# A change to a kernel

A Trainium2 kernel in Tile. Each change is traced through the code before it is run; then its result is given, and at the end why.

## The inputs

From the reference program:

~~~python
kernel_name = 'mk_adj_preln_d2_adj_1024_c7a37e'
def setup_inputs(seed: int = 0):
    np.random.seed(seed)
    _w = jnp.asarray
    def _rec_inputs():
        import jax
        import jax.numpy as jnp
        _gk = jax.random.key(seed)
        x = 7.22e-05 + 1 * jax.random.normal(jax.random.fold_in(_gk, 1), (2708, 1024), jnp.float32)
        _w = (1.0 + jnp.arange(2708, dtype=jnp.float32)) ** -0.5
        _w = _w / _w.mean()
        _pij = jnp.clip(0.0118168 * _w[:, None] * _w[None, :], 0.0, 1.0)
        _a = jax.random.uniform(jax.random.fold_in(_gk, 2), (2708, 2708)) < _pij
        adj = _a.astype(jnp.int32)
        return x, adj
    x, adj = _rec_inputs()
    def _L0_gnn_setup():
        import jax, jax.numpy as jnp
        import numpy as np
        N, D, O = (8192, 1024, 1024)
        key = jax.random.key(seed)
        ks = jax.random.split(key, 6)
        s = 1.0 / np.sqrt(D)
        x = jax.random.normal(ks[0], (N, D), dtype=jnp.float32)
        adj = jax.random.randint(ks[1], (N, N), 0, 2, dtype=jnp.int32)
        Wf = jax.random.normal(ks[2], (D, D), dtype=jnp.float32) * s
        Wg = jax.random.normal(ks[3], (D, D), dtype=jnp.float32) * s
        W = jax.random.normal(ks[4], (D, O), dtype=jnp.float32) * s
        bf = jnp.zeros((D,), dtype=jnp.float32)
        bg = jnp.zeros((D,), dtype=jnp.float32)
        bW = jnp.zeros((O,), dtype=jnp.float32)
        return {'x': x, 'adj': adj, 'Wf': Wf, 'bf': bf, 'Wg': Wg, 'bg': bg, 'W': W, 'bW': bW}
    _L0_gnn_all = _L0_gnn_setup()
    _L0_gnn_in = {k: v for k, v in _L0_gnn_all.items() if k in ('Wf', 'bf', 'Wg', 'bg', 'W', 'bW', )}
    del _L0_gnn_all
    def _L1_gnn_setup():
        import jax, jax.numpy as jnp
        import numpy as np
        N = 8192
        F_IN = 1024
        F_OUT = 1024
        ALPHA = 0.2
        NEG_INF = -9000000000000000.0
        key = jax.random.key(seed)
        k0, k1, k2, k3, k4 = jax.random.split(key, 5)
        input = jax.random.normal(k0, (N, F_IN), dtype=jnp.float32)
        W = jax.random.normal(k1, (F_IN, F_OUT), dtype=jnp.float32) * np.sqrt(2.0 / (F_IN + F_OUT)).astype(np.float32)
        a1 = jax.random.normal(k2, (F_OUT, 1), dtype=jnp.float32) * 0.05
        a2 = jax.random.normal(k3, (F_OUT, 1), dtype=jnp.float32) * 0.05
        adj = jax.random.randint(k4, (N, N), 0, 2, dtype=jnp.int32)
        return {'input': input, 'adj': adj, 'W': W, 'a1': a1, 'a2': a2}
    _L1_gnn_all = _L1_gnn_setup()
    _L1_gnn_in = {k: v for k, v in _L1_gnn_all.items() if k in ('W', 'a1', 'a2', )}
    del _L1_gnn_all
    return {
        "x": x,
        "adj": adj,
        "L0_gnn_Wf": _L0_gnn_in["Wf"],
        "L0_gnn_bf": _L0_gnn_in["bf"],
        "L0_gnn_Wg": _L0_gnn_in["Wg"],
        "L0_gnn_bg": _L0_gnn_in["bg"],
        "L0_gnn_W": _L0_gnn_in["W"],
        "L0_gnn_bW": _L0_gnn_in["bW"],
        "L1_gnn_W": _L1_gnn_in["W"],
        "L1_gnn_a1": _L1_gnn_in["a1"],
        "L1_gnn_a2": _L1_gnn_in["a2"],
    }
~~~

## The kernel

This version passes the check below. Parts that the changes do not touch are left out, as marked.

~~~python
from contextlib import ExitStack
import concourse.bass as bass
import concourse.tile as tile
from concourse import mybir
from concourse.masks import make_identity
from concourse._compat import with_exitstack
FP = mybir.dt.float32
BF = mybir.dt.bfloat16
I32 = mybir.dt.int32
AF = mybir.ActivationFunctionType
OP = mybir.AluOpType
AX = mybir.AxisListType
# ... lines 13 to 15 left out
P = 128
W = 512
B32 = 32
M1, M5, M6, M7, M3, M2, M4 = range(7)
BY_SCORES = (M1, M6, M5, M2, M7, M3, M4)
# ... lines 21 to 31 left out
        self.tc, self.nc, self.hold = tc, tc.nc, ()
# ... lines 33 to 51 left out
):
    nc = InOrder(tc)
    N, D = x.shape
    NC = D // P
    NH = NC // 2
    NP = N // W
    NM = P // 2
    NY = N - NP * W - P
    assert NP == 5 and 0 < NY <= B32 and NY % 2 == 0
    width = [W + NM, W + NM, W + NY, W, W]
    base = [sum(width[:p]) for p in range(NP)]
    F = W // P
    MONO, TINY = F * NP, F * NP + 1
    NT = TINY + 1
# ... lines 66 to 69 left out
    places.append([(slice(0, NM), base[0] + W), (slice(NM, P), base[1] + W)])
    places.append([(slice(B32 * g, B32 * g + NY), base[2] + W) for g in range(P // B32)])
    pieces = [[(t, P) for t in full(p)] + ([(MONO, NM), (MONO, NM), (TINY, NY)][p:p + 1] if p < 3 else [])
              for p in range(NP)]
    first_col = [sum(len(q) for q in pieces[:p]) for p in range(NP)]
    NCOL = sum(len(q) for q in pieces)
    HALF = first_col[1] + F
    col_of = {t: first_col[p] + i for p in reversed(range(NP)) for i, (t, _) in enumerate(pieces[p])}
    pairs = [(t, t + 1) for t in range(0, MONO, 2)]
    NQ = len(pairs)
    pair_of = {t: (t // 2, t % 2) for t in range(MONO)}
    LEFT = NQ
    units = pairs + [(MONO, TINY)]
# ... lines 83 to 91 stand in the diff
    dram = ctx.enter_context(tc.tile_pool(name="dram", bufs=1, space=bass.MemoryType.DRAM))
    def slot(name, shape=(P, WX), dt=FP):
        return slots.tile(list(shape), dt, tag="slot", name=name)
    def stream(name, shape=(P, D), dt=FP):
        return strm.tile(list(shape), dt, tag="strm", name=name)
    def in_16(o, i):
        n = o.shape[0]
        k = n // 16 * 16
        return [(o, i)] if n in (k, 1) or not k or i.shape[0] != n else [(o[:k], i[:k]), (o[k:], i[k:])]
    def load(o, i):
        for a, b in in_16(o, i):
            tc.keep_in_program_order(nc.sync.dma_start(a, b))
    def store(o, i):
        for a, b in in_16(o, i):
            nc.gpsimd.dma_start(a, b)
    def bank(name, shape=(P, W), dt=FP):
        return psum.tile(list(shape), dt, tag="bank", name=name)
    def both(name):
        return [gts.tile([P, NH * WX], FP, tag=f"gt{e}", name=f"{name}{e}") for e in range(2)]
    hs_d = [dram.tile([P, 8, NH, P], FP, name=f"hs_d{q}") for q in range(NQ)]
    NK = NQ // 2
    WH = W // 2
    hr_d = [dram.tile([P, 7, 2, 2, NK, WH], FP, name=f"hr{l}_d") for l in range(2)]
    hs2_d = [dram.tile([P, 7, 4, NK, WH], FP, name=f"hs2{l}_d") for l in range(2)]
    def rows_at(l, m, q):
        return hr_d[l][:, m, :, q % 2, q // 2]
# ... lines 118 to 124 stand in the diff
    r_d = [dram.tile([1, WX], FP, name=f"r_d{p}") for p in range(NP)]
    x1_d = [dram.tile([P if t < TINY else NY, D], FP, name=f"x1_d{t}") for t in range(NT)]
    ident = consts.tile([P, P], FP, name="ident")
    make_identity(nc, ident)
    eps = consts.tile([P, 1], FP, name="eps")
    nc.vector.memset(eps, EPS)
    ones = consts.tile([P, P], FP, name="ones")
    nc.vector.memset(ones, 1.0)
    tinyT = consts.tile([P, 2, NH, B32], FP, name="tinyT")
    carry = consts.tile([P, 2, NH, P], FP, name="carry")
    flip = [0]
    def copy(o, i):
        flip[0] ^= 1
        (nc.vector.tensor_copy if flip[0] else nc.scalar.copy)(o, i)
    later, credit = [], [0.0]
    ahead = [5]
    def put(us, go, fetch=None, takes_psum=False, ready=None):
        later.append([us, fetch, go, takes_psum, ready])
    def one():
        for it in later[:ahead[0]]:
            if it[1]:
                it[1]()
                it[1] = None
        us, _, go = later.pop(0)[:3]
        go()
        return us
    def behind(us, psum_free=False):
        credit[0] = min(credit[0] + us, 2 * us)
        while later and credit[0] > 0 and (psum_free or not later[0][3]) and (not later[0][4] or later[0][4]()):
            credit[0] -= one()
    def flush():
        while later:
            one()
    wab = [consts.tile([P, D], FP, name=f"wab{k}") for k in range(2)]
    def row_to_all(v, t):
        load(t, bass.AP(tensor=v.tensor, offset=v.offset, ap=[[0, P], [1, D]]))
        return t
    junk = consts.tile([P, W], BF, name="junk")
    def dot(o, a, b, more=0.0):
# ... lines 164 to 172 left out
    def spread(o, cols):
        at = 0
# ... lines 175 to 183 left out
    def columns_to_row(row, p, col):
        k = len(pieces[p])
        nc.gpsimd.dma_start(row[0:1, :W].rearrange("o (i p) -> p (o i)", p=P), col[:, :F])
        if k > F:
            n = pieces[p][F][1]
            nc.gpsimd.dma_start(row[0:1, W:W + n].rearrange("o n -> n o"), col[:n, F:k])
    def row_on_all(o, row, p, by=load):
        by(o[:, :width[p]], row[0:1, :width[p]].to_broadcast([P, width[p]]))
    def add(o, a, b):
        nc.vector.tensor_tensor(o, a, b, OP.add)
    def sub(o, a, b):
        nc.vector.tensor_tensor(o, a, b, OP.subtract)
# ... lines 196 to 216 left out
    def normalize(t, into=None):
        n = t[0].shape[0]
        if id(t) not in of_rows:
            moments(t)
        mv, rs = of_rows.pop(id(t))
        nc.vector.reciprocal(rs[:n, :1], rs[:n, :1])
        nc.vector.tensor_scalar(rs[:n, 1:], mv[:n, :1], rs[:n, :1], -1.0, op0=OP.mult, op1=OP.mult)
        for e in range(2):
            nc.scalar.activation((into or t)[e], t[e], AF.Relu, bias=rs[:n, 1:], scale=rs[:n, :1])
    def left_h(l, hm, ht):
        for e in range(2):
# ... lines 228 to 234 stand in the diff
        if q >= NQ - F // 2:
            s1, s2, s3, s4 = (slot(f"g{i}")[:, :W] for i in range(4))
            for m, h in ((M1, ha[0]), (M2, hb[0]), (M4, hb[1])):
                store(rows_at(l, m, q), as_blocks(h))
            on.tensor_tensor(s1, ha[1], hb[1], OP.add)
            on.tensor_tensor(s2, s1, ha[0], OP.subtract)
            for m, h in ((M5, s1), (M6, s2)):
                store(rows_at(l, m, q), as_blocks(h))
            def rest():
                on.tensor_tensor(s4, hb[0], s2, OP.subtract)
                on.tensor_tensor(s3, ha[0], ha[1], OP.subtract)
                for m, h in ((M3, s4), (M7, s3)):
                    store(rows_at(l, m, q), as_blocks(h))
# ... lines 248 to 262 left out
    def sums_h():
# ... lines 264 to 271 left out
        def second(q, two):
            (a0, a1), (b0, b1) = ((t[:, 0], t[:, 1]) for t in two)
            sub(a0, b1, a0)
            sub(b0, b0, a0)
            store(rows_at(0, slice(M6, M7 + 1), q), as_blocks(two[0]))
            store(rows_at(0, M3, q), as_blocks(b0))
            store(rows_at(0, M5, q), as_blocks(b1))
            summed[0] += 1
        for q in range(NQ):
            two = []
            put(1.4, lambda q=q, two=two: first(q, two), lambda q=q, two=two: fetch(q, two))
            put(1.4, lambda q=q, two=two: second(q, two))
    BY_QUARTERS = (M2, M6, M7, M3, M4)
    made_quarters = {}
    def put_quarters(l, m, k):
        two = []
        def fetch():
            two.append(stream("hq", (P, 4, WH)))
            load(two[0], hr_d[l][:, m, :, :, k].rearrange("p h f c -> p (h f) c"))
        def go():
            a11, a12, a21, a22 = (two[0][:, i] for i in range(4))
            o = stream("hq2", (P, 4, WH))
            s1, s2, s3, s4 = (o[:, i] for i in range(4))
            add(s1, a21, a22)
            sub(s2, s1, a11)
            sub(s3, a11, a21)
            sub(s4, a12, s2)
            store(hs2_d[l][:, m, :, k], o)
            made_quarters[l, m] = made_quarters.get((l, m), 0) + 1
        put(1.7, go, fetch)
    def quarters_until(l, m):
        while made_quarters.get((l, m), 0) < NK:
            one()
# ... lines 305 to 307 left out
    r_ = consts.tile([P, NCOL], FP, name="r")
# ... lines 309 to 311 left out
        xs, hT = {}, {}
# ... lines 313 to 432 left out
        ps = bank("M_ps")
# ... lines 434 to 451 left out
    first_h = both("hT")
# ... lines 453 to 460 left out
    nc.hold = ("vector", "scalar")
# ... lines 462 to 486 left out
    while not turned_tiles.issuperset(t for t, _ in pieces[0]):
        one()
    picks = []
    for name, gs in (("pick_lo", (0, 1)), ("pick_hi", (0, 2, 3))):
        t = consts.tile([P, P], FP, name=name)
        cols = lambda g: ident[:, B32 * g:B32 * (g + 1)]
# ... lines 493 to 499 left out
    def accumulate(left, right, K, h, order, then, evict, name, prepare={}, rate=0.0, by_k=False, more={}, room=()):
        acc = {}
        at = {M1: "x", M2: "x", M5: "y", M3: "y", M6: "z", M7: "z", M4: "v" if by_k else "z"}
        for m in order:
            start = at[m] not in acc
            if start:
                acc[at[m]] = [bank(f"{name}{at[m]}{d}") for d in range(NH)]
            ps = [t[:, :h] for t in acc[at[m]]]
            whole = K - TAIL
            for k, d in ([(k, d) for k in range(whole) for d in range(NH)] + [(k, d) for d in range(NH) for k in range(whole, K)]
                         if by_k else [(k, d) for d in range(NH) for k in range(K)]):
                nc.tensor.matmul(ps[d], left(m, k, d), right(m, k), start=(start and k == 0), stop=(k == K - 1),
                                 skip_group_check=True)
                if by_k and d == NH - 1 and k < whole and (k % 3 == 2 or k == whole - 1):
                    behind(rate)
                if by_k and d == NH - 1 and k == K // 2 and (m, k) in more:
                    more[m, k]()
                if by_k and d == NH - 1 and k == whole - 1 and m in more:
                    more[m](ps)
                if k == K - 1:
                    evict[m](d, ps[d])
                    if not by_k:
                        behind(rate, m in room)
            if by_k:
                behind(rate)
            if m in prepare:
                prepare[m]()
            if m in then:
                then[m]()
    def in_pairs(name):
        return [slot(f"{name}_{g}", (P, 2, HX)) for g in range(2)]
# ... lines 531 to 561 stand in the diff
        L = {}
        def left(m, k, d):
            if m not in L:
                L.clear()
                if p == 0:
                    L[m] = [m_left.pop((m, k)) for k in range(NH)]
                else:
                    two = [stream(f"md{m}", (P, 2, W)) for _ in range(2)]
                    for g in range(2):
                        load(two[g], md_d[:, m, 2 * g:2 * g + 2, :])
# ... lines 572 to 579 stand in the diff
            for g in range(2):
                i = lambda t: t[g][:, :, :h]
                if m == M3:
                    sub(i(B[M5]), i(u2), i(B[M1]))
                elif m == M7:
                    sub(i(B[M6]), i(B[M3]), i(B[M5]))
                    sub(i(B[M7]), i(B[M3]), i(u2))
                else:
                    sub(i(B[M4]), i(B[M2]), i(B[M6]))
        ub = lambda d: u[:, d:d + 1]
        evict = {M1: lambda d, ps: nc.scalar.copy(part(m1, d), ps),
                 M5: lambda d, ps: add(part(m15, d), ps, part(m1, d)),
                 M2: lambda d, ps: nc.scalar.activation(part(B[M1], d), ps, AF.Identity, bias=ub(d)),
# ... lines 593 to 596 left out
        accumulate(left, right, NH, h, (M1, M2, M5, M6, M3, M7, M4), then, evict, "q",
                   {M1: second, M2: fourth, M3: lambda: sides(M3), M7: lambda: sides(M7), M4: lambda: sides(M4)},
                   rate=1.2 if p == 0 else 1.5, room=(M1, M2, M7, M4) if p == 0 else ())
# ... lines 600 to 648 left out
    def first_masks(p, step):
        fetch, convert, turn = makers[p]
        if step == 0:
            fetch(0)
            fetch(1)
        elif step == 1:
            convert(0)
        else:
            turn(0, 0)
            turn(0, 1)
# ... lines 659 to 667 left out
        for i, (_, n) in enumerate(pieces[p]):
# ... lines 669 to 675 left out
        for i, (_, n) in enumerate(pieces[p]):
            nc.vector.tensor_reduce(m[:n, i:i + 1], turned[i], AX.X, OP.max)
        return m
    def inverse_sums(p, acc):
        w = width[p]
        r = slot("rr")
        for o in range(0, w, w // 2):
            ps = bank("sum_ps")[:, :w // 2]
            nc.tensor.matmul(ps, ones, acc[:, o:o + w // 2], start=True, stop=True)
            nc.vector.reciprocal(r[:, o:o + w // 2], ps)
        return r
    exps, LAG = [0], 2
    def sums_until(n):
        while summed[0] < n:
            one()
    def exps_until(n):
        while exps[0] < n:
            one()
# ... lines 694 to 699 left out
    def aggregate(l, p, S, sm, then={}, rate=3.0):
# ... lines 701 to 703 left out
        lo, hi = slice(0, h), slice(h, w)
        T1 = [slot("T1", (P, 2, HX)) for _ in range((NQ + 1) // 2)]
        t1 = lambda q: T1[q // 2][:, q % 2, :h]
        wa_ = lambda q: S[pairs[q][0]]
        wb_ = lambda q: S[pairs[q][1]]
# ... lines 709 to 711 left out
        def second():
            exps_until(2 * NQ + 2 + LAG)
            for q in range(NQ):
                sub(wa_(q)[:, hi], wb_(q)[:, hi], wa_(q)[:, hi])
            for q in range(NQ):
                sub(wa_(q)[:, lo], wb_(q)[:, hi], t1(q))
        def fourth():
            for q in range(NQ):
                sub(wb_(q)[:, lo], wb_(q)[:, lo], wa_(q)[:, lo])
        hc = {}
        def left(m, q, d):
            k, f_ = q // 2, q % 2
            if (m, k) not in hc:
                hc[m, k] = stream("hc", (P, 4, WH))
# ... lines 726 to 739 stand in the diff
            for d in range(NH):
                add(get("m15", d), ps[d], get("m15", d))
        def right(m, q):
            if m == M5:
                return t1(q)
            s = wa_(q) if m in (M1, M6, M7) else wb_(q)
            return s[:, hi if m in (M3, M7) else lo]
        G = [None, None]
        tmp = {}
        part = lambda t, d: t[d // 2][:, d % 2, :h]
        def g(e, d, s):
            if G[0] is None:
                G[:] = both("gT")
            return G[e].rearrange("p (c i) -> p c i", c=NH)[:, d, s]
        def get(name, d):
            if name not in tmp:
                tmp[name] = in_pairs(name)
            return part(tmp[name], d)
# ... lines 758 to 764 left out
        order, prepare = (M1, M5, M2, M6, M3, M7, M4), {M5: second, M2: fourth}
        if first:
            order, prepare = (M1, M2, M4, M5, M6, M3, M7), {M1: second, M2: fourth}
            evict[M4] = lambda d, ps: add(get("m14", d), ps, get("m1", d))
            evict[M7] = lambda d, ps: (add(g(1, d, hi), ps, get("m15", d)), add(g(1, d, lo), ps, get("m14", d)))
        inverse = []
        of = lambda e, s: G[e].rearrange("p (c i) -> p c i", c=NH)[:, :, s]
        by = lambda s, k: inverse[0][:, s].rearrange("p (o i) -> p o i", o=1).to_broadcast([P, NH, k])
        def scale():
            for e, s, k in ((0, slice(0, w), w), (1, hi, h)):
                nc.gpsimd.tensor_tensor(of(e, s), of(e, s), by(s, k), OP.mult)
        accumulate(left, right, NQ, h, order, then, evict, "g",
                   {**prepare, M3: lambda: inverse.append(inverse_sums(p, sm)), M7: scale}, rate=rate,
# ... lines 778 to 783 stand in the diff
        b11, b12, b21, b22 = los[:, :W], los[:, W:], his[:, :W], his[:, W:]
        t1 = slot("wT1")[:, :W]
        sub(t1, b12, b11)
        sub(b12, b22, b12)
        sub(b22, b22, t1)
        sub(b21, b21, b22)
        for i, s in enumerate((t1, b22, b12, b21)):
            store(wt_d[l][:, i, k, :], s)
    def load_W(l, m):
        ts = [stream("w", (P, 2, W)) for _ in range(2)]
        for g, t in enumerate(ts):
            if m in (M1, M2, M3):
                r, c = (2 * g * P, 0) if m == M1 else ((2 * g + NH) * P, 0 if m == M2 else W)
# ... lines 797 to 800 left out
    def project(l, p, G, finish, then={}, by_pair=False, rate=2.0):
# ... lines 802 to 823 left out
        def for_other(m, w_):
# ... lines 825 to 828 left out
            for k in range(NH):
                if other == MONO:
                    nc.tensor.matmul(ps, carry[:, e, k], w_[k], start=(start and k == 0), stop=(k == NH - 1),
                                     skip_group_check=True)
# ... lines 833 to 845 left out
        for j, group in enumerate([[t] for t in todo] if by_pair else [todo]):
            acc, tmp = {}, {}
            left = lefts.pop(j)
            for m in order:
# ... lines 850 to 853 left out
                for i, (ta, tb, _, _) in enumerate(group):
# ... lines 855 to 857 left out
                    for k in range(NH):
                        nc.tensor.matmul(ps, left[i][m][:, k, :], w_[k], start=(start and k == 0), stop=(k == NH - 1),
                                         skip_group_check=True)
# ... lines 861 to 881 left out
                    behind(rate)
                if other and m in (M1, M2, M5, M3):
                    for_other(m, w_)
                if m in then:
                    then.pop(m)()
                if by_pair and m == M6 and j + 1 < len(todo):
                    lefts[j + 1] = [left_of(*todo[j + 1])]
    wa = consts.tile([P, 2, NC], FP, name="wa")
    f = [consts.tile([P, n], FP, name=f"f{k}") for k, n in enumerate((NCOL, NT))]
    f2s = consts.tile([P, NT], FP, name="f2s")
    for k in range(2):
# ... lines 893 to 898 stand in the diff
                    row_to_all(a, wab[k2])
                ab.extend(halves(t) for t in wab)
            rows[l, k] = [load_rows(w_in[l], c, "w_rows") for c in (k, k + NH)]
        def go(l, k):
            two = rows.pop((l, k))
            if l == 1:
                for i, c in enumerate((k, k + NH)):
# ... lines 906 to 914 stand in the diff
    known = set()
    mx = [None] * NP
    def once(q, k):
        return NY if units[q][k] == TINY else P
    def raise_max(p, q, k, mk):
        w, n = width[p], once(q, k)
        if mx[p] is None:
            mx[p] = slot(f"mx{p}")
            nc.gpsimd.memset(mx[p], -2 * BIG)
        t = units[q][k]
        nc.vector.scalar_tensor_tensor(mx[p][:n, :w], mk[:n], f[1][:n, t:t + 1], mx[p][:n, :w], op0=OP.add, op1=OP.max)
# ... lines 926 to 930 left out
    def scores(p, B):
        w = width[p]
        h = w // 2
        lo, hi = slice(0, h), slice(h, w)
# ... lines 935 to 941 left out
        S = [None] * NT
        rates = (0.6, 1.0, 0.65, 0.65, 0.65)
        lefts = {}
        def product(q, m, ps, start):
            n, i = P, BY_SCORES.index(m)
            if i % 2 == 0:
                t = stream("As", (P, 2, NH, P))
                lefts[q] = t
                k = min(2, 7 - i)
                load(t[:, :k].rearrange("p m c j -> p (m c j)"),
                     hs_d[q][:, i:i + k].rearrange("p m c j -> p (m c j)"))
            for c in range(NH):
                nc.tensor.matmul(ps[:n, :h], lefts[q][:, i % 2, c, :n], B[m][c // 2][:, c % 2, :h],
                                 start=(start and c == 0), stop=(c == NH - 1), skip_group_check=True)
# ... lines 956 to 971 left out
        nc.hold = ("vector",)
        left_over = None
# ... lines 974 to 1011 left out
        sm, st = slot("Sa"), slot("Sb")
        S[MONO], S[TINY] = sm, st
        X, Y, Z = (bank(f"s{k}") for k in "xyz")
# ... lines 1015 to 1036 left out
        for s, pick in zip((lo, hi), picks):
            V = bank("sv")
# ... lines 1039 to 1043 left out
        nc.hold = ()
        return S, acc
    def softmax(p, S, m):
        w = width[p]
        mb, sm = slot("mb"), slot("sm")
# ... lines 1049 to 1063 left out
        return sm
    def shifts1(p, between=None):
        k, t0 = len(pieces[p]), first_col[p]
        top = column_max(p, mx[p], between)[:, :k]
        f1 = f[0][:, t0:t0 + k]
        z, m, c, d = (stats.tile([P, 5], FP, name=nm)[:, :k] for nm in ("z", "m1", "none", "m2"))
        nc.vector.tensor_add(z, f1, top)
        nc.vector.tensor_scalar(c, top, -BIG / 2, None, op0=OP.is_ge)
        nc.vector.tensor_scalar(d, top, -BIG / 2, -BIG, op0=OP.is_lt, op1=OP.mult)
        nc.vector.scalar_tensor_tensor(m, z, ALPHA, z, op0=OP.mult, op1=OP.max)
        nc.vector.tensor_mul(m, m, c)
        nc.vector.tensor_add(m, m, d)
# ... lines 1076 to 1082 stand in the diff
            c = t if k else col_of[t]
            dot(f[k][:, c:c + 1], done_rows[t], halves(wab[k]))
            if k == 1:
                nc.vector.tensor_scalar(f2s[:, t:t + 1], f[1][:, t:t + 1], ALPHA, None, op0=OP.mult)
            elif t == MONO:
                nc.gpsimd.dma_start(f[0][:NM, HALF:HALF + 1], f[0][NM:, c:c + 1])
        q, k = pair_of.get(t, (LEFT, t - MONO))
        mine = units[q]
        whole = all(s in done_rows for s in mine)
        if panel_of[t] == NP - 1:
            done_rows[t] = row_halves("h_last")
            normalize(xt, done_rows[t])
# ... lines 1095 to 1101 left out
            else:
                raise_later.pop()()
                dots(1)
                raise_it()
                put(1.6, lambda: dots(0))
                rest = []
                make = lambda: rest.append(pair_h(1, q, *(done_rows[s] for s in pairs[q])))
                if q == NQ - 1:
                    got["zm"] = shifts1(0, make)
                else:
                    make()
# ... lines 1113 to 1118 stand in the diff
            for p in range(NP):
                if generated[p] > q:
                    put_max(p, q)
        put(1.5, lambda: moments(xt))
        put(0.5, lambda: normalize(xt))
        put(1.6, lambda: dots(0))
        put(1.6, lambda: dots(1))
        if whole and q == LEFT:
            put(0.0, lambda: left_h(1, *(done_rows[s] for s in mine)))
            put(0.0, met)
# ... lines 1129 to 1134 stand in the diff
        return [t[:, e] for e in range(2)]
    def bias_of_W(o, n, k):
        return bass.AP(tensor=bw.tensor, offset=bw.offset + o, ap=[[0, n], [1, k]])
    def finish0(p):
        xs, seen = {}, {}
        def start(ts):
            for t in ts:
                if p == NP - 1:
                    first_mask[t] = load_mask(0, *pair_of[t])
                if t == TINY:
# ... lines 1145 to 1177 left out
    got = {}
    generated = [0] * NP
    before, spreaded = {}, []
    def scores_before():
        w = width[0]
        f1b = slot("f1b")
        def go(q, mk):
            n, t = P, pairs[q][0]
            before[t] = slot("P")
            s = before[t][:n, :w]
            nc.scalar.activation(s, f1b[:n, :w], AF.Identity, bias=f2s[:n, t:t + 1], scale=ALPHA)
            nc.vector.scalar_tensor_tensor(s, f1b[:n, :w], f[1][:n, t:t + 1], s, op0=OP.add, op1=OP.max)
            add(s, s, mk[0][:n, :w])
        spread(f1b, columns_of(0, f[0][:, first_col[0]:]))
        for q in range(NQ):
            if panel_of[pairs[q][0]] < NP - 1 and panel_of[pairs[q][1]] < NP - 1:
                mk = []
                put(1.8, lambda q=q, mk=mk: go(q, mk), lambda q=q, mk=mk: mk.append(load_mask(0, q, 0)))
    def take_max(p):
        got["m"] = column_max(p, got["acc"])
    def take_softmax(p):
        got["sm"] = softmax(p, got["S"], got["m"])
    B = project_q(0, {M1: lambda: first_masks(0, 0), M2: lambda: first_masks(0, 1), M7: lambda: first_masks(0, 2)})
    G = {}
    for p in range(NP):
        got["S"], got["acc"] = scores(p, B)
        generated[p] = NQ + 1
# ... lines 1205 to 1237 stand in the diff
        w = width[p]
        ub, vb1, sm = slot("ub"), slot("vb1"), slot("sm")
        def spreads():
            spread(ub, columns_of(p, z))
            spread(vb1, columns_of(p, m))
        if p == 0:
            mb = slot("mb")
            spread(mb, columns_of(p, shift))
        else:
            spreads()
        S = [None] * NT
# ... lines 1249 to 1280 left out
    def finish1(p):
# ... lines 1282 to 1293 left out
        def go(t, e, c):
# ... lines 1295 to 1297 left out
            if t == TINY:
                for ps, to in by_quarters(out, places[t][0][1], e):
                    store(to, xs[t][e][ps])
                return
            for ps, r in places[t]:
                store(out[r:r + ps.stop - ps.start, e * W:(e + 1) * W], xs[t][e][ps])
        return start, None, go
    def take_shifts(p):
        flush()
        got["zm"] = shifts1(p)
    def take_weights(p):
        got["P"] = weights1(p, *got["zm"])
    take_weights(0)
    for p in range(NP):
# ... lines 1312 to 1319 stand in the diff
_OUTS = [((2708, 1024), "float32")]
def kernel(**inputs):
    import numpy as _np
    import concourse.bacc as _bacc
    import concourse.tile as _tile
    from concourse import mybir as _mybir
    from concourse.bass_utils import run_bass_kernel_spmd as _run
    nc = _bacc.Bacc("TRN2", target_bir_lowering=False, num_devices=1)
    arrays, args = {}, []
    for name in _INS:
        a = _np.ascontiguousarray(inputs[name])
        arrays[f"in_{name}_dram"] = a
        args.append(nc.dram_tensor(f"in_{name}_dram", a.shape, _mybir.dt.from_np(a.dtype), kind="ExternalInput").ap())
    for i, (shape, dtype) in enumerate(_OUTS):
        dt = _mybir.dt.from_np(_np.dtype(dtype))
        args.append(nc.dram_tensor(f"out_{i}_dram", shape, dt, kind="ExternalOutput").ap())
# ... lines 1336 to 1338 left out
    got = tuple(r.results[0][f"out_{i}_dram"] for i in range(len(_OUTS)))
    return got[0]
~~~

## The check

Each version is built for the chip and then run in the instruction-level simulator with its race detector on. The run must end, and the outputs must be finite and agree with the reference within bounds. A version can fail by a data race, a semaphore race, a deadlock, NaN or inf, wrong values, a read of memory that it has not written, or a refusal by the build. The simulator fills memory that was never written with NaN and refuses most reads of bytes that still belong to an earlier tile. Tile gives a tile its slot at its first write; tiles of one tag take their slots in the order in which the code first writes them, while other ready work may be reordered; a deadlock over slots is found when the kernel is built.

## Change 1, to the kernel above

~~~diff
--- before.py
+++ after.py
@@ -83,9 +83,8 @@
     order_of_units = [(q, k) for k in range(2) for q in range(NQ)] + [(LEFT, 0), (LEFT, 1)]
     WX, HX = width[0], width[0] // 2
     consts = ctx.enter_context(tc.tile_pool(name="consts", bufs=1))
-    slots = ctx.enter_context(tc.tile_pool(name="slots", bufs=48))
+    slots = ctx.enter_context(tc.tile_pool(name="slots", bufs=53))
     strm = ctx.enter_context(tc.tile_pool(name="strm", bufs=10))
-    quarters = ctx.enter_context(tc.tile_pool(name="quarters", bufs=5))
     gts = ctx.enter_context(tc.tile_pool(name="gts", bufs=1))
     stats = ctx.enter_context(tc.tile_pool(name="stats", bufs=4))
     psum = ctx.enter_context(tc.tile_pool(name="psum", bufs=8, space=bass.MemoryType.PSUM))
@@ -118,7 +117,7 @@
     def as_blocks(t):
         return t.rearrange("p m (h c) -> p m h c", h=2) if len(t.shape) == 3 else t.rearrange("p (h c) -> p h c", h=2)
     hsl_d = dram.tile([P, 2, NH, P], FP, name="hsl_d")
-    hgl_d = [dram.tile([P, 2, W + P], FP, name=f"hgl{l}_d") for l in range(2)]
+    hgl_d = [dram.tile([P, 2, W + 2 * P], FP, name=f"hgl{l}_d") for l in range(2)]
     md_d = dram.tile([P, 7, NH, W], FP, name="md_d")
     wt_d = [dram.tile([P, 4, NH, W], FP, name=f"wt{l}_d") for l in range(2)]
     mk_d = [dram.tile([P, NQ + 1, 2, width[p]], BF, name=f"mk_d{p}") for p in range(NP)]
@@ -228,7 +227,7 @@
             store(hgl_d[l][:, e, :W], hm[e])
             for d in range(NH):
                 g = slice(B32 * d, B32 * (d + 1))
-                store(hgl_d[l][g, e, W:], ht[e][g, d * P:(d + 1) * P])
+                store(hgl_d[l][g, e, W:], ht[e][g, d // 2 * 2 * P:(d // 2 + 1) * 2 * P])
     def pair_h(l, q, ha, hb):
         n = P
         on = nc.vector
@@ -531,31 +530,36 @@
     def project_q(p, then={}):
         w = width[p]
         h = w // 2
-        R = first_h if p == 0 else both("hT")
-        lo, hi = (t.rearrange("p (c i) -> p c i", c=NH) for t in R)
+        halved = lambda t: [t.rearrange("p (c i) -> p c i", c=NH)[:, 2 * g:2 * g + 2] for g in range(2)]
+        lo, hi = ((halved(t) for t in first_h) if p == 0 else
+                  ([stream("hT", (P, 2, WX)) for _ in range(2)] for _ in range(2)))
         o = 0
         for t, n in pieces[p]:
             if p == 0:
                 break
             for e, side in enumerate((lo, hi)):
-                s = side[:, :, o:o + n]
-                if t == TINY:
-                    nc.scalar.copy(s, tinyT[:, e, :, :NY])
-                elif t == MONO:
-                    load(s, hsl_d[:, e, :, NM:])
-                else:
-                    q, k = pair_of[t]
-                    load(s, hs_d[q][:, (BY_SCORES.index(M4 if k else M2) if e else 7 if k else BY_SCORES.index(M1))])
+                for g in range(2):
+                    s, cs = side[g][:, :, o:o + n], slice(2 * g, 2 * g + 2)
+                    if t == TINY:
+                        nc.scalar.copy(s, tinyT[:, e, cs, :NY])
+                    elif t == MONO:
+                        load(s, hsl_d[:, e, cs, NM:])
+                    else:
+                        q, k = pair_of[t]
+                        load(s, hs_d[q][:, (BY_SCORES.index(M4 if k else M2) if e else 7 if k else BY_SCORES.index(M1)), cs])
             o += n
         T1 = in_pairs("qT1")
+        lo_, hi_ = slice(0, h), slice(h, w)
         for g in range(2):
-            sub(T1[g][:, :, :h], lo[:, 2 * g:2 * g + 2, h:w], lo[:, 2 * g:2 * g + 2, :h])
-        sub(lo[:, :, h:w], hi[:, :, h:w], lo[:, :, h:w])
+            sub(T1[g][:, :, :h], lo[g][:, :, h:w], lo[g][:, :, :h])
+        for g in range(2):
+            sub(lo[g][:, :, h:w], hi[g][:, :, h:w], lo[g][:, :, h:w])
         def second():
             for g in range(2):
-                sub(lo[:, 2 * g:2 * g + 2, :h], hi[:, 2 * g:2 * g + 2, h:w], T1[g][:, :, :h])
+                sub(lo[g][:, :, :h], hi[g][:, :, h:w], T1[g][:, :, :h])
         def fourth():
-            sub(hi[:, :, :h], hi[:, :, :h], lo[:, :, :h])
+            for g in range(2):
+                sub(hi[g][:, :, :h], hi[g][:, :, :h], lo[g][:, :, :h])
         B = [in_pairs(f"B{m}") for m in range(7)]
         m1, m15, u2 = in_pairs("m1"), in_pairs("m15"), in_pairs("u2")
         part = lambda t, d: t[d // 2][:, d % 2, :h]
@@ -572,8 +576,8 @@
                     L[m] = [two[k // 2][:, k % 2] for k in range(NH)]
             return L[m][k][:, d * P:(d + 1) * P]
         def right(m, k):
-            return {M1: lo[:, k, :h], M2: hi[:, k, :h], M3: hi[:, k, h:w], M5: T1[k // 2][:, k % 2, :h],
-                    M6: lo[:, k, :h], M7: lo[:, k, h:w], M4: hi[:, k, :h]}[m]
+            t, s = {M1: (lo, lo_), M2: (hi, lo_), M3: (hi, hi_), M5: (T1, lo_), M6: (lo, lo_), M7: (lo, hi_), M4: (hi, lo_)}[m]
+            return t[k // 2][:, k % 2, s]
         def plus(o, a, bias, b):
             nc.vector.scalar_tensor_tensor(o, a, bias, b, op0=OP.add, op1=OP.add)
         def sides(m):
@@ -726,14 +730,14 @@
                 load(hc[m, k], hr_d[l][:, m, :, :, k].rearrange("p h f c -> p (h f) c"))
             return hc[m, k][:, d // 2 * 2 + f_, d % 2 * P:(d % 2 + 1) * P]
         def left_over(ps, e, s, start=False):
-            two = stream("hl", (P, W + P))
+            two = stream("hl", (P, W + 2 * P))
             load(two, hgl_d[l][:, e])
             for d in range(NH):
                 nc.tensor.matmul(ps[d], two[:, d * P:(d + 1) * P], S[MONO][:, s], start=start, stop=False,
                                  skip_group_check=True)
             for d in range(NH):
                 g = slice(B32 * d, B32 * d + NY)
-                nc.tensor.matmul(ps[d], two[g, W:], S[TINY][g, s], start=False, stop=start, skip_group_check=True)
+                nc.tensor.matmul(ps[d], two[g, W + d % 2 * P:W + (d % 2 + 1) * P], S[TINY][g, s], start=False, stop=start, skip_group_check=True)
         def into_m15():
             ps = [bank(f"gw{d}")[:, :h] for d in range(NH)]
             left_over(ps, 1, hi, True)
@@ -778,6 +782,160 @@
                    by_k=True, more={M2: lambda ps: left_over(ps, 0, lo), M3: lambda ps: left_over(ps, 0, hi),
                                     M4: lambda ps: left_over(ps, 1, lo), (M7, NQ // 2): into_m15})
         nc.vector.tensor_tensor(of(1, lo), of(1, lo), by(lo, h), OP.mult)
+        return [t.rearrange("p (c i) -> p c i", c=NH) for t in G]
+    def aggregate_quartered(l, p, S, sm, then={}, rate=3.0, fine=1.2):
+        w = width[p]
+        h = w // 2
+        hb = h // 2
+        lo, hi = slice(0, h), slice(h, w)
+        T1 = [slot("T1", (P, 2, HX)) for _ in range(NK)]
+        t1 = lambda q: T1[q // 2][:, q % 2, :h]
+        wa_ = lambda q: S[pairs[q][0]]
+        wb_ = lambda q: S[pairs[q][1]]
+        G = both("gT")
+        quad = lambda e, s: G[e].rearrange("p (c i) -> p c i", c=NH)[:, :, s]
+        exps_until(NQ)
+        for q in range(NQ):
+            sub(t1(q), wa_(q)[:, hi], wa_(q)[:, lo])
+        def operand(m, q):
+            if m in (M5, M4):
+                return t1(q)
+            s = wa_(q) if m in (M1, M6, M7) else wb_(q)
+            return s[:, hi if m in (M3, M7) else lo]
+        hc = {}
+        def left(m, q, d):
+            k, f_ = q // 2, q % 2
+            if (m, k) not in hc:
+                hc[m, k] = stream("hc", (P, 4, WH))
+                load(hc[m, k], hr_d[l][:, m, :, :, k].rearrange("p h f c -> p (h f) c"))
+            return hc[m, k][:, d // 2 * 2 + f_, d % 2 * P:(d % 2 + 1) * P]
+        def part_of(m, k, i):
+            f_, b = i
+            return operand(m, 2 * k + f_)[:, b * hb:(b + 1) * hb]
+        sums = {}
+        def quarter_sums(m):
+            for k in range(NK):
+                r11, r12, r21, r22 = (part_of(m, k, i) for i in ((0, 0), (0, 1), (1, 0), (1, 1)))
+                four = slot("quarter", (P, 4, WX // 4))
+                t = {n: four[:, i, :hb] for i, n in enumerate((M5, M6, M7, M4))}
+                sub(t[M5], r12, r11)
+                sub(t[M6], r22, t[M5])
+                sub(t[M7], r22, r12)
+                sub(t[M4], r21, t[M6])
+                sums[m, k] = t
+        def inner_right(m, n, k):
+            return sums[m, k][n] if n in sums[m, k] else part_of(m, k, {M1: (0, 0), M2: (1, 0), M3: (1, 1)}[n])
+        def product(m, n, ps, start):
+            quarters_until(l, m)
+            t = stream("hc2", (P, NK, WH))
+            if n in (M1, M2, M4):
+                load(t, hr_d[l][:, m, int(n == M4), int(n != M1)])
+            else:
+                load(t, hs2_d[l][:, m, {M5: 0, M6: 1, M7: 2, M3: 3}[n]])
+            for k in range(NK):
+                for d in range(2):
+                    nc.tensor.matmul(ps[:, d], t[:, k, d * P:(d + 1) * P], inner_right(m, n, k),
+                                     start=(start and k == 0 and d == 0), stop=(k == NK - 1), skip_group_check=True)
+            behind(fine)
+        def bank2(name):
+            return bank(name)[:, :2 * hb].rearrange("p (d i) -> p d i", d=2)
+        def left_over(banks, e, s, fresh):
+            two = stream("hl", (P, W + 2 * P))
+            load(two, hgl_d[l][:, e])
+            cols = lambda b: slice(s.start + b * hb, s.start + (b + 1) * hb)
+            for (a, b), ps in banks.items():
+                for d in range(2):
+                    c = 2 * a + d
+                    nc.tensor.matmul(ps[:, d], two[:, c * P:(c + 1) * P], S[MONO][:, cols(b)],
+                                     start=((a, b) in fresh and d == 0), stop=False, skip_group_check=True)
+            for d in range(2):
+                for (a, b), ps in banks.items():
+                    g = slice(B32 * (2 * a + b), B32 * (2 * a + b) + NY)
+                    nc.tensor.matmul(ps[:, d], two[g, W + d * P:W + (d + 1) * P], S[TINY][g, cols(b)], start=False, stop=True,
+                                     skip_group_check=True)
+        def first_sums():
+            exps_until(2 * NQ + 2 + LAG)
+            quarter_sums(M2)
+        def second():
+            for q in range(NQ):
+                sub(wa_(q)[:, lo], wb_(q)[:, hi], t1(q))
+            for q in range(NQ):
+                sub(wa_(q)[:, hi], wb_(q)[:, hi], wa_(q)[:, hi])
+        def fourth():
+            for q in range(NQ):
+                sub(t1(q), wb_(q)[:, lo], wa_(q)[:, lo])
+        def first_product(d, ps):
+            nc.scalar.copy(quad(0, lo)[:, d], ps)
+            nc.scalar.copy(quad(1, lo)[:, d], ps)
+        accumulate(left, operand, NQ, h, (M1, M5), then,
+                   {M1: first_product, M5: lambda d, ps: add(quad(0, hi)[:, d], ps, quad(0, lo)[:, d])}, "g",
+                   {M5: second}, rate=rate, by_k=True, more={(M5, NQ // 2): first_sums})
+        inverse = []
+        by = lambda s, c, k: inverse[0][:, s].rearrange("p (o i) -> p o i", o=1).to_broadcast([P, c, k])
+        def scale():
+            for t, s, k in ((quad(0, slice(0, w)), slice(0, w), w), (quad(1, hi), hi, h)):
+                nc.gpsimd.tensor_tensor(t, t, by(s, NH, k), OP.mult)
+        place = {M2: [(0, lo)], M6: [(0, hi), (1, lo)], M7: [(1, hi), (1, lo)], M3: [(0, hi)], M4: [(1, lo)]}
+        more_of = {M2: (0, lo), M3: (0, hi), M4: (1, lo)}
+        def into_place(m, V, r):
+            for e, s in place[m]:
+                o = quad(e, s)[:, 2 * r:2 * r + 2]
+                add(o, V[r][:, :, :h], o)
+        def corner():
+            four = {(a, b): bank2("gu") for a in range(2) for b in range(2)}
+            left_over(four, 1, hi, four)
+            for (a, b), ps in four.items():
+                at = lambda e: quad(e, slice(h + b * hb, h + (b + 1) * hb))[:, 2 * a:2 * a + 2]
+                add(at(1), ps, at(0))
+        before_next = {M2: lambda: (fourth(), quarter_sums(M6)), M6: lambda: quarter_sums(M7),
+                       M7: lambda: quarter_sums(M3), M3: lambda: quarter_sums(M4)}
+        left_out = None
+        for m in BY_QUARTERS:
+            V = in_pairs("V")
+            c11, c12 = (V[0][:, :, b * hb:(b + 1) * hb] for b in range(2))
+            c21, c22 = (V[1][:, :, b * hb:(b + 1) * hb] for b in range(2))
+            X = bank2("gx")
+            product(m, M1, X, True)
+            nc.scalar.copy(c21, X)
+            if left_out:
+                left_out()
+            Z = bank2("gz")
+            product(m, M6, Z, True)
+            add(c12, Z, c21)
+            Y = bank2("gy")
+            product(m, M5, Y, True)
+            add(c22, Y, c21)
+            if m == M7:
+                corner()
+            if m in before_next:
+                before_next[m]()
+            product(m, M2, X, False)
+            if m not in more_of:
+                nc.scalar.copy(c11, X)
+            product(m, M7, Z, False)
+            add(c22, Z, c22)
+            product(m, M3, Y, False)
+            if m in more_of:
+                U = bank2("gu")
+                left_over({(0, 0): X, (0, 1): Y, (1, 0): Z, (1, 1): U}, *more_of[m], [(1, 1)])
+                nc.scalar.copy(c11, X)
+            add(c12, Y, c12)
+            if m in more_of:
+                add(c22, U, c22)
+            into_place(m, V, 0)
+            def left_out(m=m, V=V, Z=Z, c21=c21):
+                product(m, M4, Z, False)
+                add(c21, Z, c21)
+                into_place(m, V, 1)
+                if m == M3:
+                    scale()
+            if m == M6:
+                inverse.append(inverse_sums(p, sm))
+            if m in then:
+                then[m]()
+        left_out()
+        o = quad(1, lo)
+        nc.vector.tensor_tensor(o, o, by(lo, NH, h), OP.mult)
         return [t.rearrange("p (c i) -> p c i", c=NH) for t in G]
     w_in = [w0, w1]
     def right_of_W(l, k, los, his):
@@ -893,6 +1051,7 @@
         nc.vector.memset(f[k], 0.0)
     def prepare_W():
         ab, rows = [], {}
+        todo_W[0] = 2 * NH
         def fetch(l, k):
             if l == 1 and not ab:
                 for k2, a in enumerate((a1, a2)):
@@ -906,9 +1065,14 @@
                     for j in range(2):
                         dot(wa[:, j, c:c + 1], halves(two[i]), ab[j])
             right_of_W(l, k, *two)
+            todo_W[0] -= 1
         for l in range(2):
             for k in range(NH):
                 put(2.7 if l == 0 else 8.0, lambda l=l, k=k: go(l, k), lambda l=l, k=k: fetch(l, k))
+    todo_W = [0]
+    def flush_W():
+        while todo_W[0]:
+            one()
     def spread_wa():
         for k in range(2):
             spread(wab[k], [wa[:, k, c:c + 1] for c in range(NC)])
@@ -1076,7 +1240,7 @@
         sub(z, f1, m)
         nc.vector.scalar_tensor_tensor(c, f1, ALPHA, m, op0=OP.mult, op1=OP.subtract)
         return z, c, m
-    done_rows, first_mask, raise_later = {}, {}, []
+    done_rows, first_mask, raise_later, quads_met = {}, {}, [], {}
     def rows_done(t, xt):
         done_rows[t] = xt
         def dots(k):
@@ -1113,6 +1277,9 @@
                 rest[0]()
                 for p in range(1, NP):
                     put_max(p, q)
+                if q == NQ - 1:
+                    for m in BY_QUARTERS:
+                        put_quarters(1, m, q // 2)
             return
         def met():
             known.add(q)
@@ -1129,6 +1296,10 @@
         elif whole:
             put(2.7, lambda: pair_h(1, q, *(done_rows[s] for s in pairs[q])))
             put(0.0, met)
+            quads_met[q // 2] = quads_met.get(q // 2, 0) + 1
+            if quads_met[q // 2] == 2:
+                for m in BY_QUARTERS:
+                    put_quarters(1, m, q // 2)
     def halves_of_tiny(name):
         t = slot(name)[:, :2 * P].rearrange("p (e j) -> p e j", e=2)
         nc.gpsimd.memset(t, 0.0)
@@ -1205,33 +1376,31 @@
         ahead[0] = 2
         S = got["S"]
         hooks = {M1: lambda p=p: take_max(p), M2: lambda p=p: take_softmax(p)}
+        masks = {m: lambda i=i, p=p: first_masks(p + 1, i) for i, m in enumerate((M6, M3, M7) if p == 0 else (M1, M5, M7))}
         if p == 0:
+            for t in range(1, NP):
+                columns_to_row(r_d[t], t, r_[:, first_col[t]:])
             hooks[M1] = lambda: (take_max(0), sums_until(3))
             sums_h()
+            B = project_q(1, hooks)
+            ahead[0] = 1
+            G[0] = aggregate(0, 0, S, got["sm"], {M4: lambda: sums_until(NQ), M5: prepare_W, **masks})
+            ahead[0] = 2
+            for m in BY_QUARTERS:
+                for k in range(NK):
+                    put_quarters(0, m, k)
+            continue
+        if p == 1:
+            flush_W()
+            spread_wa()
+        nc.hold = ("vector",)
+        project(0, p - 1, G.pop(p - 1), finish0(p - 1), hooks)
+        nc.hold = ()
+        if p == NP - 1:
+            scores_before()
+        G[p] = aggregate_quartered(0, p, S, got["sm"])
         if p + 1 < NP:
-            B = project_q(p + 1, hooks)
-        else:
-            nc.hold = ("vector",)
-            project(0, p - 1, G.pop(p - 1), finish0(p - 1), hooks)
-            nc.hold = ()
-            scores_before()
-        then = {M4: lambda: sums_until(NQ), M5: prepare_W} if p == 0 else {}
-        ahead[0] = 1 if p == 0 else 2
-        if p == NP - 2:
-            then[M2] = lambda: first_masks(NP - 1, 0)
-            then[M6] = lambda: first_masks(NP - 1, 1)
-            then[M7] = lambda: first_masks(NP - 1, 2)
-        G[p] = aggregate(0, p, S, got["sm"], then)
-        if p == 0:
-            flush()
-            ahead[0] = 2
-            for s in range(1, NP):
-                columns_to_row(r_d[s], s, r_[:, first_col[s]:])
-            spread_wa()
-        if p < NP - 2:
-            project(0, p, G.pop(p), finish0(p), {M1: lambda p=p: first_masks(p + 1, 0),
-                                                 M5: lambda p=p: first_masks(p + 1, 1),
-                                                 M7: lambda p=p: first_masks(p + 1, 2)})
+            B = project_q(p + 1, masks)
     flush()
     project(0, NP - 1, G.pop(NP - 1), finish0(NP - 1), by_pair=True, rate=0.0)
     def weights1(p, z, m, shift):
@@ -1312,8 +1481,8 @@
         S, sm = got["P"]
         then = {}
         if p + 1 < NP:
-            then = {M3: lambda p=p: take_shifts(p + 1), M7: lambda p=p: take_weights(p + 1)}
-        g = aggregate(1, p, S, sm, then, rate=4.0)
+            then = dict(zip((M7, M3) if p else (M3, M7), (lambda p=p: take_shifts(p + 1), lambda p=p: take_weights(p + 1))))
+        g = (aggregate_quartered if p else aggregate)(1, p, S, sm, then, rate=4.0)
         project(1, p, g, finish1(p), by_pair=(p == NP - 1), rate=1.7)
 _INS = ["x", "adj", "L0_gnn_Wf", "L0_gnn_bf", "L0_gnn_Wg", "L0_gnn_bg", "L0_gnn_W", "L0_gnn_bW",
         "L1_gnn_W", "L1_gnn_a1", "L1_gnn_a2"]
~~~

### Trace

1. Diff in order.
- Pools: `slots` goes 48→53 and the `quarters` pool goes.
- `hgl_d` is widened to `W + 2 * P` columns; `left_h` stores 256 columns per 32-row group.
- `project_q`: lo/hi move from tag `gt{e}` to four `stream("hT", (P, 2, WX))`; `right` is re-indexed.
- `left_over` in `aggregate` indexes the wide rows.
- New `aggregate_quartered`: slots `T1`, `quarter`, `V`; banks gx, gy, gz, gu; stream `hc2`.
- `todo_W` and `flush_W` are added; `rows_done` puts layer-1 quarters.
- The main loop is reordered: project p-1 after scores p, masks in other hooks, `columns_to_row` earlier, the flush after p=0 gone.
- Layer 1 uses the quartered form for p>0.

2. Constants: N=2708, NY=20, width=[576,576,532,512,512], NQ=10, NK=5, WH=256, NH=4, MONO=20, TINY=21, NT=22. A slot is 2304 bytes.

3. Does SBUF fit? Largest `strm` tile: `hc2` = 5·256·4 = 5120 bytes (`hT` is 4608). strm 51200, slots 53·2304 = 122112, gts 2·9216 = 18432. Visible consts: ident 512, ones 512, eps 32, tinyT 1024, carry 4096, wab 8192, junk 1024, picks 1024, wa 64, and r, f, f2s about 400: about 16880. The sum is about 208624. The Trainium skill gives 224 KiB less 16 KiB of scratch, about 208 KiB. About 4.2 KB remains for `stats`, whose visible tiles are 32 padded bytes times 4 buffers each; thirty such tags would fit. Some stats lines are left out, so it is tight, but nothing printed exceeds it.

4. Are the wide tiny rows consistent? Group d stores columns `d // 2 * 2 * P` onward, 256 wide. Old `left_over` takes `W + d % 2 * P`, which is quarter d. The quartered one takes group 2a+b at `W + d * P`, which is quarter 2a+d, matching `c = 2 * a + d`. Must each group hold both quarters? `dot(f[k][:, c:c + 1], done_rows[t], halves(wab[k]))` takes full 512-column halves, and `places` repeats TINY on four groups. The tile's filling is left out; the printed uses fit full rows on each group.

5. Inner algebra. `put_quarters` makes s1=a21+a22, s2=s1-a11, s3=a11-a21, s4=a12-s2. `quarter_sums` makes T1=r12-r11, T2=r22-T1, T3=r22-r12, T4=r21-T2. X=P1 goes to c21; c12=P6+P1; c22=P5+P1; X+=P2 gives c11; Z+=P7 gives c22=P1+P5+P6+P7; Y+=P3 gives c12=P1+P6+P5+P3; Z+=P4 gives c21=P1+P6+P7+P4. All four are the Winograd outputs. The left-over enters Z only after c22 has read it, and U supplies c22's share. Width 532 gives h=266, hb=133, and 2·133=266 covers the half exactly.

6. Outer algebra. (0,lo) and (1,lo) start as P1, (0,hi) as P1+P5. `corner` at M7 copies (0,hi) into (1,hi); by then `left_out()` for M6 has run with r=1, so both row halves hold P1+P5+P6. `fourth` writes `t1(q)` = wb lo − wa lo after M5 has used t1, and M4 reads t1. `scale` runs in M3's `left_out`, after `inverse` is appended at M6; (1,lo) is scaled at the end. Values agree.

7. Two d-halves share one bank: does `start` wipe one? `start and k == 0 and d == 0` clears the bank on the first matmul only; d=1 then finds clear bits and overwrites, as the Trainium skill's PSUM page describes for two groups with disjoint columns. `left_over` uses the same `d == 0` rule for fresh banks. Each bank gets one row group of TINY matmuls, so concurrent row tiles go to different banks.

8. Banks: x and y in `accumulate` are 4+4=8. At `corner`, X, Y, Z plus four gu is 7 of 8; the old Z ended in `left_out`. Enough.

9. Do quarter prefetches read `hr_d[1]` before its stores? `one()` fetches `later[:ahead[0]]`, with ahead 2 in this loop. The queue is pair_h, met, quarter M2. With pair_h at the head only met is in the window; with met at the head the stores have been issued. The `put(0.0, met)` entry closes it. Quad 4 is put after `rest[0]()`. Each (1,m) reaches NK=5. For layer 0, `sums_until(NQ)` at M4 precedes the puts.

10. The flush at p=0 is removed. `flush_W` drains until eight `go` calls have run, before `spread_wa` overwrites wab and before `project(0, 0, ...)` reads `wt_d`. `columns_to_row` for t≥1 now precedes `project_q(1, ...)`; where `r_` is filled is left out, and only that `scores(0, B)` has already run is visible.

11. gts has one buffer per tag. `G.pop(p - 1)` is projected before `both("gT")` in the next aggregate, and hT no longer takes that tag. Streams in `project_q`: four hT, two to four md, up to two fetched ahead and the `hq2` of a quarter entry that runs: about ten on the visible lines.

12. Slots in `aggregate_quartered`: S 22, T1 5, sm or rr 1. At the start of M6, the M2 and M6 quarters are 10 and two V pairs 4, until `left_out`: 42 in all. The same holds at M7. By M3 wa's ten are free. Five mx make 47. At p=4, f1b makes 48, leaving five for the eight `before[t]` tiles.

13. Are more than five "P" tiles written before M7's `left_out`? They are queued behind panel 3's rows (four tiles at about 5.2, two pair_h at 2.7, five quarters at 1.7, about 35, plus max entries). Credit before that point is a few 3.0 steps in each of two products and some fourteen of 1.2, about 41. The first P tiles then come near M7, a few at most. The margin is thin, and hidden slot users are not visible.

14. Layer-1 hooks: M7 then M3 follows `BY_QUARTERS`, so shifts precede weights. At M3 the old pairs are dead: T1 5, quarters 10, V up to 4, rr 1, two left S, up to two mx and 26 new make about 50 of 53.

15. Weighing: algebra, flags, layout and ordering close on printed lines. The riskiest access is the prefetched quarter load, closed by the `met` entry. The residual risks are slot exhaustion at p=4, which would be a deadlock at build, and then SBUF space. The forecast is a pass.

Verdict before the run: it passes the check (chance of passing: 66 in 100).

### Result

The version passed the check. It also gave the right result on a Trainium2 chip.

## Why change 1 passed

A near version failed with a data race:

~~~text
PsumBankConflict: PSUM bank conflict (core 0): PE WRITE(gx_5483) and the earlier PE WRITE(gx_5483) both use PSUM bank 7, partitions 0-31, and nothing orders them: the earlier instruction is PE instruction #1852 and engine PE is only synchronized with PE instructions through #1833. PSUM collision: two Tensor Engine matmuls from different row tiles (stationary operands at SBUF partitions 0 and 32, tiling mode 32x128) write the same PSUM bank quadrant (partitions 0-127 and 0-127) without ordering. The PE array runs different row tiles of one tiling mode concurrently; on trn2 this is NRT error 1004 (PSUM_COLLISION) at 4 or more fp32 columns per matmul and silently wrong sums at 1-2 columns.
[cut]
~~~

From that version to this one (the hunks that bear on the fault; 3 others are left out):

~~~diff
--- before.py
+++ after.py
@@ -118,5 +118,5 @@
         return t.rearrange("p m (h c) -> p m h c", h=2) if len(t.shape) == 3 else t.rearrange("p (h c) -> p h c", h=2)
     hsl_d = dram.tile([P, 2, NH, P], FP, name="hsl_d")
-    hgl_d = [dram.tile([P, 2, W + P], FP, name=f"hgl{l}_d") for l in range(2)]
+    hgl_d = [dram.tile([P, 2, W + 2 * P], FP, name=f"hgl{l}_d") for l in range(2)]
     md_d = dram.tile([P, 7, NH, W], FP, name="md_d")
     wt_d = [dram.tile([P, 4, NH, W], FP, name=f"wt{l}_d") for l in range(2)]
@@ -228,5 +228,5 @@
             for d in range(NH):
                 g = slice(B32 * d, B32 * (d + 1))
-                store(hgl_d[l][g, e, W:], ht[e][g, d * P:(d + 1) * P])
+                store(hgl_d[l][g, e, W:], ht[e][g, d // 2 * 2 * P:(d // 2 + 1) * 2 * P])
     def pair_h(l, q, ha, hb):
         n = P
@@ -849,10 +849,9 @@
                     nc.tensor.matmul(ps[:, d], two[:, c * P:(c + 1) * P], S[MONO][:, cols(b)],
                                      start=((a, b) in fresh and d == 0), stop=False, skip_group_check=True)
-            for r in range(2):
+            for d in range(2):
                 for (a, b), ps in banks.items():
-                    d = r ^ b
-                    c = 2 * a + d
-                    g = slice(B32 * c, B32 * c + NY)
-                    nc.tensor.matmul(ps[:, d], two[g, W:], S[TINY][g, cols(b)], start=False, stop=True, skip_group_check=True)
+                    g = slice(B32 * (2 * a + b), B32 * (2 * a + b) + NY)
+                    nc.tensor.matmul(ps[:, d], two[g, W + d * P:W + (d + 1) * P], S[TINY][g, cols(b)], start=False, stop=True,
+                                     skip_group_check=True)
         def first_sums():
             exps_until(2 * NQ + 2 + LAG)
~~~

The weak point: the TINY products of `aggregate_quartered`, where each bank holds two d-halves and the leftover rows sit in 32-partition groups. The rule is on the Trainium skill's PSUM page and in the message: TensorE matmuls from different row tiles of one tiling mode may not write one bank quadrant at the same time, and queue order does not separate them.

The near version used `d = r ^ b` and `c = 2 * a + d`, with the operands starting at partition `B32 * c`. Bank (0,0), which is `X` ("gx"), therefore took group 0 at r=0 and group 1 at r=1: start partitions 0 and 32, as the message reports for `gx_5483`. Reordering the loop did not order the pair.

This version takes `g = slice(B32 * (2 * a + b), ...)` for both d. The TINY matmuls of each bank meet one row tile: X 0, Y 1, Z 2, U 3, and in `corner` likewise. That requires group 2a+b to hold both column quarters of half a. The store of `d // 2 * 2 * P:(d // 2 + 1) * 2 * P` into the widened `hgl_d` supplies them, and `W + d * P` selects quarter 2a+d. The simulator and the chip run both gave right results.

The trace in hindsight. Step 7 decided it: "Each bank gets one row group of TINY matmuls"; step 4 supplies the layout.

Steps 1 and 11 err: "hT no longer takes that tag". At p=0 `first_h = both("hT")` still takes `gt{e}`; only p>0 uses the stream.

Step 13's "some fourteen of 1.2" holds for the `left_out()` that is called in M7's iteration, where step 12 has its peak: 6 (M2) + 7 (M6) + 1 (M7's X) = 14 products. Its schedule is still a guess, since `TAIL` and other slot users are unprinted.

Steps 3, 10, 11, 12 and 14 lean on left-out lines; step 14's 26 new slots include some not printed. The pass settles the doubts about SBUF space and slot deadlock.

To carry over. When several output pieces are packed into one PSUM bank and their operands start at different 32-partition groups, list the row tile and tiling mode of every matmul per bank; two row tiles of one tiling mode in one bank quadrant need ordering or separate banks, and loop order gives none.
